# A change to a kernel

A Trainium2 kernel in raw Bass. Each change is traced through the code before it is run; then its result is given, and at the end why.

## The inputs

From the reference program:

~~~python
kernel_name = 'mk_perceiver_d1_seqx_r4_7ed362'
~~~

The reference program's inputs, by name, type and shape:

~~~text
x: float32 [1, 256, 512]
ctx_2048: float32 [1, 4096, 512]
mask_BxSx4224_bf0: bool [1, 256, 1056]
L0_xattn_wq: float32 [512, 512]
L0_xattn_wk: float32 [512, 512]
L0_xattn_wv: float32 [512, 512]
L0_xattn_wo: float32 [512, 512]
L0_attn_Wqa: float32 [512, 192]
L0_attn_g_qa: float32 [192]
L0_attn_Wqb: float32 [192, 3072]
L0_attn_Wkva: float32 [512, 192]
L0_attn_g_kva: float32 [128]
L0_attn_Wkvb: float32 [128, 4096]
L0_attn_Wo: float32 [2048, 512]
L0_ffn_router_w: float32 [512, 32]
L0_ffn_router_bias: float32 [32]
L0_ffn_w_gate: float32 [32, 512, 256]
L0_ffn_w_up: float32 [32, 512, 256]
L0_ffn_w_down: float32 [32, 256, 512]
L0_ffn_sw_gate: float32 [512, 512]
L0_ffn_sw_up: float32 [512, 512]
L0_ffn_sw_down: float32 [512, 512]
~~~

## The kernel

This version passes the check below. Parts that the changes do not touch are left out, as marked.

~~~python
from contextlib import ExitStack
import numpy as np
import concourse.bass as bass
from concourse import mybir
F32 = mybir.dt.float32
F32R = mybir.dt.float32r
ALU = mybir.AluOpType
ACT = mybir.ActivationFunctionType
AX = mybir.AxisListType.X
P = 128
T = 256
D = 512
NC = D // P
CTX = 4096
NG = CTX // 512
KEYS = CTX + T
HEADS, NOPE, ROPE, VDIM = 16, 128, 64, 128
Q_RANK, KV_RANK = 192, 128
QB = Q_RANK - P
PAIRS = HEADS // 2
E, GROUPS, TOP_GROUPS, TOP, I = 32, 8, 4, 8, 256
# ... lines 22 to 26 left out
XSCALE = 1.0 / float(np.sqrt(D))
MSCALE = float(NOPE + ROPE) ** -0.5
MASKED = -1e30
TAKEN = -3e38
T_WQ, T_WK, T_CT, T_WV, T_CN, T_WO, T_QKV, T_M = 0, 1, 2, 10, 11, 19, 20, 21
T_E = T_M + PAIRS
OFF = (0, 1280, 2304)
SLOT = 3072
X_SIZES = (1024, 1024)
Q_SIZES = (768, 768)
M_SIZES = (896, 1024)
# ... lines 38 to 52 stand in the diff
V_H = V_LN3 + 4
class Tile:
    def __init__(self, j, s):
        self.slot = s % 2
        self.loaded = (j + (s // 2 + 1)) * 16
        self.number = j * 2 + s
    def split(self, k):
        return self.number + 1 if k < 2 else self.number + (1 - T_E)
    def free(self, k):
        return self.number - 1 if k < 2 else self.number + (-1 - T_E)
def perceiver_layer(nc, x, small, wq, wk, wv, wo, ctx_t, ctx_n, w_qkv, w_rope, w_mla, w_exp, out):
    with ExitStack() as ctx:
        def sb(name, shape, dt=F32):
            return ctx.enter_context(nc.sbuf_tensor(name, shape, dt))
        def sem(name):
            return ctx.enter_context(nc.semaphore(name))
        bank = [ctx.enter_context(nc.psum_tensor(f"bank{b}", [P, 512], F32)) for b in range(8)]
        raw = sb("raw", [P, 2, SLOT])
        w_hi = sb("w_hi", [P, 2, SLOT], F32R)
        w_lo = sb("w_lo", [P, 2, SLOT], F32R)
        smalls = sb("smalls", [P, C_END])
        first_rows = sb("first_rows", [P, 2 * (D + P)])
        res = first_rows[:, :].rearrange("p (h n) -> p h n", h=2)[:, :, 0:D]
        ident = first_rows[:, D:D + P]
        zero_r = sb("zero_r", [P, P], F32R)
        xn = sb("xn", [P, 2, D])
# ... lines 79 to 104 stand in the diff
        def op(at, *shape):
            v = operands[:, at:at + int(np.prod(shape))]
            names = "abc"[:len(shape)]
            if len(shape) == 1:
                return v
# ... lines 110 to 118 stand in the diff
        kvc_hi, kvc_lo = ckr_hi[:, 0, :], ckr_lo[:, 0, :]
        kr_hi, kr_lo = ckr_hi[:, 1, :], ckr_lo[:, 1, :]
        mqk_hi, mqk_lo = op(4608, 2, 2, T), op(5632, 2, 2, T)
        mq_hi, mq_lo = mqk_hi[:, :, 0, :], mqk_lo[:, :, 0, :]
        mk_hi, mk_lo = mqk_hi[:, :, 1, :], mqk_lo[:, :, 1, :]
        mv_hi, mv_lo = op(7168, 2, 2, T), op(8192, 2, 2, T)
        mpt_hi, mpt_lo = op(9216, 2, 512), op(10240, 2, 512)
# ... lines 126 to 132 stand in the diff
        qkv_row = row(2176, 768).rearrange("p (h n) -> p h n", h=2)
        qc_row = row(640, 512).rearrange("p (h n) -> p h n", h=2)
        kvc_row = row(1408, 256).rearrange("p (h n) -> p h n", h=2)
# ... lines 136 to 158 left out
        used = [sem(f"used{k}") for k in range(3)]
        bank_full = [sem(f"bank_full{b}") for b in range(8)]
        ev_hi = sem("ev_hi")
        ev_lo = sem("ev_lo")
# ... lines 163 to 166 left out
        power_set = sem("power_set")
        var_ready = sem("var_ready")
        rstd_ready = sem("rstd_ready")
# ... lines 170 to 178 stand in the diff
        last_rope = sem("last_rope")
        rows_ready = sem("rows_ready")
        m_bias_ready = sem("m_bias_ready")
# ... lines 182 to 200 left out
        def split_hi(act, t, k, sizes, first=False):
            act.wait_ge((loaded_b if k else loaded_a)[t.slot], t.loaded)
            if not first:
                act.wait_ge(used[k], t.free(k))
            at, n = OFF[k], sizes[k]
            act.copy(w_hi[:, t.slot, at:at + n], raw[:, t.slot, at:at + n]).then_inc(hi_split[k], 1)
        def split_lo(eng, t, k, sizes):
            eng.wait_ge(hi_split[k], t.split(k))
            at, n = OFF[k], sizes[k]
            eng.tensor_tensor(w_lo[:, t.slot, at:at + n], raw[:, t.slot, at:at + n],
                              w_hi[:, t.slot, at:at + n].bitcast(F32), ALU.subtract) \
               .then_inc(lo_split[k], 1)
# ... lines 213 to 226 left out
        def out_hi(act, b, full, hi, n, rows=slice(0, P), at=0, scale=1.0):
            act.wait_ge(bank_full[b], full)
            act.activation(hi, bank[b][rows, at:at + n], ACT.Copy, scale=scale).then_inc(ev_hi, 1)
        def out_lo(dve, b, number, hi, lo, n, rows=slice(0, P), at=0):
            dve.wait_ge(ev_hi, number)
            dve.tensor_tensor(lo, bank[b][rows, at:at + n], hi.bitcast(F32), ALU.subtract) \
               .then_inc(ev_lo, 1)
        def flat(v):
            return v.rearrange("p a b -> p (a b)")
        def half(h):
            return slice(h * P, h * P + P)
        def chunks(v, b, h, rows, at, n):
            return v[rows, at:at + n, half(h)], bank[b][rows, 0:n * P].rearrange("p (c n) -> p c n", c=n)
        def half_hi(act, b, full, hi, h, n, rows=slice(0, P), at=0):
# ... lines 241 to 243 left out
        def half_lo(dve, b, number, hi, lo, h, n, rows=slice(0, P), at=0):
# ... lines 245 to 248 left out
        def tokens_hi(act, b, full, hi, h):
            for k in range(2):
                half_hi(act, b + k, full, hi, h, 2, at=2 * k)
        def tokens_lo(dve, b, number, hi, lo, h):
            for k in range(2):
                half_lo(dve, b + k, number + k, hi, lo, h, 2, at=2 * k)
# ... lines 255 to 266 left out
        def rope_keys(eng, h):
# ... lines 268 to 270 left out
            eng.tensor_tensor(kr_cos[h], raw_k, cos, ALU.mult).then_inc(kr_part, 1)
# ... lines 272 to 276 left out
            both = [P, 2, ROPE]
            eng.tensor_tensor(kr_row[:, h, :].rearrange("p (d n) -> p d n", d=2),
                              kr_cos[h].unsqueeze(1).broadcast_to(both), kr_sin[h].unsqueeze(1).broadcast_to(both),
                              ALU.add).then_inc(kr_done, 1)
        block = ctx.enter_context(nc.Block())
        @block.sync
        def _(sp):
            def load(t, src, sizes, first=False):
                for part, k, at, n in ((loaded_a, 0, 0, sizes[0]), (loaded_b, 1, sizes[0], sum(sizes[1:]))):
                    if not first:
                        sp.wait_ge(lo_split[k], t.free(k))
                    sp.dma_start(raw[:, t.slot, OFF[k]:OFF[k] + n], src[:, at:at + n]).then_inc(part[t.slot], 16)
# ... lines 289 to 296 left out
            sp.dma_start(rope_raw, w_rope[:, :, :]).then_inc(rope_w_loaded, 16)
# ... lines 298 to 314 left out
            for k, (h, at, n) in enumerate(((0, 0, 512), (1, 0, 256), (1, 256, 256))):
                sp.wait_ge(res_done, 4 + 2 * NE - 1 + k)
                sp.dma_start(out[:, h, at:at + n], res[:, h, at:at + n]).then_inc(stored, 16)
            sp.wait_ge(stored, 48)
        @block.tensor
        def _(pe):
            def product(o, a, b, start, stop, told=None):
                ins = pe.matmul(o, a[0], b[0], start=start, stop=False)
                if told is not None:
# ... lines 324 to 331 stand in the diff
                pe.wait_ge(lo_split[k], t.split(k))
            def wcols(t, at, n, rows=P):
                return w_hi[0:rows, t.slot, at:at + n], w_lo[0:rows, t.slot, at:at + n]
            def x_chunk(t, c, at=0, n=512):
                return wcols(t, OFF[c // 2] + (c % 2) * 512 + at, n)
            def transpose_half(src, h, b, ready_sem, count, told=None):
                pe.wait_ge(ready_sem, count)
                for c in range(NC):
                    ins = pe.transpose(bank[b + c // 2][:, (c % 2) * P:(c % 2) * P + P],
                                       src[:, h, c * P:c * P + P], ident)
                    if told is not None and c == 0:
                        ins.then_inc(told, 1)
                    if c % 2:
                        ins.then_inc(bank_full[b + c // 2], 1)
            def project_t(t, first_bank, told=None, split=None):
                for m in range(NC):
                    b = first_bank + m // 2
                    for c in range(NC):
                        if m == 0 and c % 2 == 0:
                            ready(t, c // 2)
                            if split is not None:
                                pe.wait_ge(ev_lo, split + c // 2)
                        ins = product(bank[b][:, (m % 2) * T:(m % 2) * T + T], x_chunk(t, c, m * P, P),
                                      (xt_hi[:, c, :], xt_lo[:, c, :]), c == 0, c == NC - 1,
                                      told if m == c == 0 else None)
                        if m == NC - 1 and c == 1:
# ... lines 358 to 379 stand in the diff
            def project_q():
                for c in range(NC):
                    if c % 2:
                        ready(Tile(0, T_WQ), c // 2)
                    else:
                        pe.wait_ge(wq_lo_split, c // 2 + 1)
                        pe.wait_ge(ev_lo, V_LN1 + 2 + c // 2)
                    for m in range(NC):
# ... lines 388 to 390 left out
                        if c == 1 and m == NC - 1:
                            ins.then_inc(used[0], 1)
# ... lines 393 to 400 left out
            for h in range(2):
                transpose_half(xn, h, 4 * h, xn_ready, h + 1)
                for _ in range(2 + 2 * h):
                    zeros(7, True)
            project_q()
            project_t(Tile(0, T_WK), 4, told=used[1])
# ... lines 407 to 423 stand in the diff
            score_group(0, 1)
# ... lines 425 to 482 stand in the diff
                pe.wait_ge(qc_ready, 2 * (h + 1))
                for c in range(2):
                    ins = pe.transpose(bank[4 + 3 * h][:, c * P:c * P + P], qc_row[:, h, c * P:c * P + P], ident)
                ins.then_inc(bank_full[4 + 3 * h], 1)
            def transpose_kv(h):
                pe.wait_ge(rows_ready, h + 1)
                pe.transpose(bank[5 + h][:, 0:P], kvc_row[:, h, :], ident)
                ins = pe.transpose(bank[5 + h][:, P:2 * P], kr_row[:, h, :], ident)
                ins.then_inc(bank_full[5 + h], 1)
            def qkv_half(h, midway):
                t = Tile(0, T_QKV)
                for c in range(NC):
                    if c % 2 == 0:
                        pe.wait_ge(ev_lo, V_LN2 + 2 * h + c // 2)
# ... lines 497 to 500 left out
                    if h == 1 and c == 1:
                        ins.then_inc(used[0], 1)
# ... lines 503 to 521 left out
            pe.wait_ge(ev_lo, V_C)
# ... lines 523 to 526 left out
            pe.wait_ge(ev_lo, V_C + 1)
# ... lines 528 to 547 left out
            def rope_scores(told=None):
                for h, at, n in ((1, 0, T), (0, T, P)):
                    for a, b in ((qr_hi, kr_hi), (qr_hi, kr_lo), (qr_lo, kr_hi)):
                        for hd in range(2):
                            rows = slice(hd * ROPE, hd * ROPE + ROPE)
                            ins = pe.matmul(bank[2 + hd][:, at:at + n], a[rows, h, :], b[rows, 0:n],
                                            start=h == 1 and a is qr_hi and b is kr_hi, stop=False,
                                            skip_group_check=True)
# ... lines 556 to 590 left out
            def pair_step(j, s, first_out=False):
# ... lines 592 to 613 left out
                normed, rope = j * 8 + 4 * s, j * 2 + (s + 2)
# ... lines 615 to 649 left out
            last = Tile(0, T_M + PAIRS - 1)
            ring = (PAIRS - 1) % 2
            def score_last():
# ... lines 653 to 661 left out
                for d in range(2):
                    for a, b in ((qr_hi, kr_hi), (qr_hi, kr_lo), (qr_lo, kr_hi)):
                        for hd in range(2):
                            h = hd ^ d
                            rows = slice(hd * ROPE, hd * ROPE + ROPE)
# ... lines 667 to 784 left out
            pe.wait_ge(ev_lo, V_H + 1)
# ... lines 786 to 799 left out
            def down_last():
                s = NE - 1
                t = Tile(0, T_E + s)
                pe.wait_ge(ev_lo, V_H + s)
                ready(t, 1)
                for h, b, at, n in ((0, 6, 0, 512), (1, 7, 0, 256), (1, 0, 256, 256)):
                    if b > 5:
                        pe.wait_ge(res_done, 2 * s + h + 1)
# ... lines 808 to 814 left out
        def _(act):
# ... lines 816 to 827 left out
            for b in range(2):
                out_hi(act, 4 + b, F45["k"], flat(k_hi[:, 2 * b:2 * b + 2, :]), 512)
            act.wait_ge(small_loaded, 16)
            act.copy(flat(rw_hi[:, :, :]), smalls[:, C_RW:C_RW + NC * E]).then_inc(consts_rounded, 1)
            act.wait_ge(rope_w_loaded, 16)
            for c in (slice(0, 2), slice(2, 4)):
                act.copy(rope_w[:, 0, c, :], rope_raw[:, c, :]).then_inc(rope_w_hi, 1)
            with act.Fori(0, NG // 2) as j:
# ... lines 836 to 880 stand in the diff
            tokens_hi(act, 4, F45["ln2"], xt_hi, 1)
            def compressed_q_hi(h):
                half_hi(act, 4 + 3 * h, (F67 if h else F45)["c"], qc_hi, h, 2)
            def compressed_kv_hi(h):
                half_hi(act, 5 + h, (F67 if h else F45)["c"], ckr_hi, h, 2)
            def rope_rows(h, g):
                b = h if g else 2 + h
                act.wait_ge(bank_full[b], (F01 if g else F23)["rope"])
                act.copy(q_raw[:, h, g * 512:g * 512 + 512], bank[b][:, :]).then_inc(q_raw_ready, 1)
# ... lines 890 to 902 left out
            def head_exps(j, s, hd):
                for i, (h, at, n) in enumerate(((1, 0, T), (0, T, P))):
# ... lines 905 to 907 left out
                    act.activation(p, p, ACT.Exp, bias=m_bias[:, k:k + 1], scale=-1.0,
                                   accum_out=m_sum[:, k:k + 1]).then_inc(m_exp, 1)
# ... lines 910 to 924 left out
            act.activation(qr_hi, bank[5][:, 0:T].rearrange("p (h n) -> p h n", h=2), ACT.Copy).then_inc(ev_hi, 1)
# ... lines 926 to 944 left out
            def last_exp(h, hd):
# ... lines 946 to 949 left out
                act.activation(p, p, ACT.Exp, bias=m_bias[:, k:k + 1], scale=-1.0,
                               accum_out=m_sum[:, k:k + 1]).then_inc(m_exp, 1)
# ... lines 952 to 1004 left out
        def _(dve):
            step = [0]
            def then(ins):
                step[0] += 1
                ins.then_inc(vec, 1)
                dve.wait_ge(vec, step[0])
# ... lines 1011 to 1017 left out
            def normalize(h, roots):
                dve.wait_ge(rstd_ready, roots)
                dve.tensor_scalar(xn[:, h, :], res[:, h, :], mean_var[:, h, 0:1], rstd[:, h:h + 1],
                                  ALU.subtract, ALU.mult).then_inc(xn_ready, 1)
            def add_to_residual(b, full, h, number):
                dve.wait_ge(bank_full[b + h], full)
                dve.tensor_tensor(res[:, h, :], bank[b + h][:, :], res[:, h, :], ALU.add) \
                   .then_inc(res_done, 1)
                dve.wait_ge(res_done, number)
# ... lines 1027 to 1042 left out
            split_pair_lo(V_Q, 2, q_hi, q_lo)
            for k in range(2):
                split_lo(dve, Tile(0, T_CT), k, X_SIZES)
            split_pair_lo(V_K, 4, k_hi, k_lo)
            dve.wait_ge(consts_rounded, 1)
            dve.tensor_tensor(flat(rw_lo[:, :, :]), smalls[:, C_RW:C_RW + NC * E],
                              flat(rw_hi[:, :, :]).bitcast(F32), ALU.subtract).then_inc(rw_split, 1)
            for k, c in enumerate((slice(0, 2), slice(2, 4))):
# ... lines 1051 to 1097 stand in the diff
                dve.tensor_scalar(xn[:, h, :], res[:, h, :], mean_var[:, h, 0:1], None, ALU.subtract) \
                   .then_inc(xn_ready, 1)
                dve.tensor_scalar(var_eps[:, h:h + 1], mean_var[:, h, 1:2], LN_EPS, None, ALU.add) \
                   .then_inc(var_ready, 1)
            def gained_q(h):
                dve.wait_ge(bank_full[2 + h], F23["qkv"])
                both = [P, 2, QB]
                dve.tensor_tensor(qc_row[:, h, 0:P], bank[2 + h][:, 0:P], smalls[:, C_GQ:C_GQ + P],
                                  ALU.mult).then_inc(qc_ready, 1)
                dve.tensor_tensor(qc_row[:, h, P:2 * P].rearrange("p (d n) -> p d n", d=2),
                                  bank[2 + h][:, P:Q_RANK].unsqueeze(1).broadcast_to(both),
                                  smalls[:, C_GQ + P:C_GQ + Q_RANK].unsqueeze(1).broadcast_to(both),
                                  ALU.mult).then_inc(qc_ready, 1)
# ... lines 1111 to 1122 left out
            def kv_rows(h):
                dve.wait_ge(rstd_ready, 5 + h)
                dve.wait_ge(kr_done, h + 1)
                dve.scalar_tensor_tensor(out=kvc_row[:, h, :], in0=qkv_row[:, h, Q_RANK:Q_RANK + KV_RANK],
                                         scalar=rstd[:, 3 + 2 * h:4 + 2 * h], in1=smalls[:, C_GKV:C_GKV + KV_RANK],
                                         op0=ALU.mult, op1=ALU.mult).then_inc(rows_ready, 1)
            def query_scales():
                roots = rstd[:, 2:6].rearrange("p (h k) -> p h k", k=2)[:, :, 0]
                then(dve.tensor_tensor(q_root[:, :], roots, rstd[:, 0:2], ALU.mult))
                dve.tensor_scalar(q_neg[:, :], q_root[:, :], -MSCALE, None, ALU.mult).then_inc(q_scale_ready, 1)
                dve.wait_ge(q_scale_ready, 1)
            def compressed_q_lo(h):
# ... lines 1135 to 1149 stand in the diff
            gained_q(0)
            scaled_rows(0)
            mean_square(0, 0)
# ... lines 1153 to 1170 left out
            def head_bias(j, s, hd):
                dve.wait_ge(bank_full[2 + hd], j * 4 + (F23["scores"] + 2 * s))
                for h, at, n in ((1, 0, T), (0, T, P)):
                    masked_scores(2 + hd, at, n, pair_probs[:, hd, at:at + n], h, 2 * hd + h)
            def head_normalize(j, s, hd):
                dve.wait_ge(m_exp, j * 8 + (4 * s + 2 * hd + 2))
                k = slice(2 * hd, 2 * hd + 2)
                dve.reciprocal(m_inv[:, k], m_sum[:, k]).then_inc(m_inv_ready, 1)
                dve.wait_ge(m_inv_ready, j * 4 + (2 * s + hd + 1))
                for h, at, n in ((1, 0, T), (0, T, P)):
                    v = pair_probs[:, hd, at:at + n]
                    dve.tensor_scalar(v, v, m_inv[:, 2 * hd + h:2 * hd + h + 1], None, ALU.mult).then_inc(m_norm, 1)
# ... lines 1183 to 1367 left out
            def last_add():
                s = NE - 1
                for h, b, full, at, n in ((0, 6, F6["moe"] + s // 2, 0, 512), (1, 7, F7["moe"] + s // 2, 0, 256),
                                          (1, 0, F01["moe"] + NE // 2, 256, 256)):
                    dve.wait_ge(bank_full[b], full)
                    dve.wait_ge(res_done, 3 + 2 * s + h)
                    dve.scalar_tensor_tensor(out=res[:, h, at:at + n], in0=bank[b][:, 0:n], scalar=weights[:, h, s:s + 1],
                                             in1=res[:, h, at:at + n], op0=ALU.mult, op1=ALU.add).then_inc(res_done, 1)
# ... lines 1376 to 1393 left out
        def _(pool):
# ... lines 1395 to 1398 left out
            pool.memset(zero_r.bitcast(F32)[:, :], 0.0).then_inc(zeroed, 1)
            pool.memset(power[:, :], -0.5).then_inc(power_set, 1)
# ... lines 1401 to 1406 stand in the diff
                root(3 + h, h, 1)
            pool.wait_ge(lo_split[1], Tile(0, T_QKV).split(1))
            split_lo(pool, Tile(0, T_M), 1, M_SIZES)
# ... lines 1410 to 1412 left out
            for pair in range(1, PAIRS):
                if pair == PAIRS // 2:
# ... lines 1415 to 1417 left out
                else:
                    pool.wait_ge(bank_full[3], F23["pt"] + 2 * (pair - 2))
# ... lines 1420 to 1422 left out
def _rope_tables():
    half = np.arange(0, ROPE, 2, dtype=np.float32) / np.float32(ROPE)
# ... lines 1425 to 1431 left out
def kernel(**inputs):
# ... lines 1433 to 1435 left out
    rows = np.zeros((P, 2, D + P), np.float32)
# ... lines 1437 to 1441 left out
    for at, table in ((C_COS, cos), (C_SIN, sin)):
# ... lines 1443 to 1470 left out
        return np.stack(np.split(w, 2, axis=axis))
# ... lines 1472 to 1490 left out
~~~

## The check

Each version is built for the chip and then run in the instruction-level simulator with its race detector on. The run must end, and the outputs must be finite and agree with the reference within bounds. A version can fail by a data race, a semaphore race, a deadlock, NaN or inf, wrong values, a read of memory that it has not written, or a refusal by the build. The simulator fills memory that was never written with NaN and refuses most reads of bytes that still belong to an earlier tile.

## Change 1, to the kernel above

~~~diff
--- before.py
+++ after.py
@@ -38,15 +38,17 @@
 E_SIZES = (1280, 1024, 768)
 C_MASK, C_COS, C_SIN, C_RW, C_BIAS, C_GQ, C_GKV, C_TIE = 0, 256, 512, 768, 896, 960, 1152, 1280
 C_END = C_TIE + 2 * GROUPS * GROUPS
-F01 = dict(ln1=1, s_even=2, s_new=6, pt_even=7, ot=11, ln2=12, rope=13, y=14, ln3=15, h_t=16, moe=16)
-F23 = dict(q=1, s_odd=2, pt_new=6, pt_odd=7, ot=11, qkv=12, rope=13, scores=14, pt=15, ln3=30, moe=30)
+F01 = dict(ln1=1, s_even=2, ln2=8, rope=9, y=10, ln3=11, h_t=12, moe=12)
+F0 = dict(s_new=6, sums=7)
+F1 = dict(tops=6, top_all=7)
+F23 = dict(q=1, s_odd=2, o=6, qkv=7, rope=8, scores=9, pt=10, ln3=25, moe=25)
 F45 = dict(ln1=1, k=2, v=3, wo=4, ln2=5, c=6)
 F4 = dict(qk=7, o_last=15, rows=16, moe=17)
 F5 = dict(rope_t=7, o=8, o_last=15, rows=16, moe=17)
-F67 = dict(pv=1, c=2, rows=11)
+F67 = dict(o=1, c=2, rows=11)
 F6 = dict(v=3, router=12, moe=13)
 F7 = dict(qk=3, score=12, moe=13)
-V_LN1, V_Q, V_K, V_V, V_PT, V_OT, V_LN2, V_C, V_M0 = 1, 5, 7, 9, 11, 29, 33, 37, 41
+V_LN1, V_Q, V_K, V_P0, V_V, V_PN, V_P1, V_OT, V_LN2, V_C, V_M0 = 1, 5, 7, 9, 12, 14, 15, 22, 26, 30, 34
 V_MLA = V_M0 + 4
 PER_PAIR = 6
 V_LN3 = V_MLA + (PAIRS - 1) * PER_PAIR + 4
@@ -79,26 +81,22 @@
         var_eps = sb("var_eps", [P, 6])
         power = sb("power", [P, 6])
         rstd = sb("rstd", [P, 6])
-        neg_max = sb("neg_max", [P, 2])
-        exp_bias = sb("exp_bias", [P, 2])
+        top_row = sb("top_row", [P, 2])
+        row_sum = sb("row_sum", [P, 2])
         weights = sb("weights", [P, 2, NE])
         xt_hi = sb("xt_hi", [P, NC, T], F32R)
         xt_lo = sb("xt_lo", [P, NC, T], F32R)
-        probs = sb("probs", [P, 2, 2, 512])
-        o_row = sb("o_row", [P, 2, D])
+        rope_raw = sb("rope_raw", [P, 4, 512])[:, :, :]
+        tops = sb("tops", [P, 4, T])
         rw_hi = sb("rw_hi", [P, NC, E], F32R)
         rw_lo = sb("rw_lo", [P, NC, E], F32R)
         stat = sb("stat", [P, 2, 6])
         mean_var = sb("mean_var", [P, 2, 2])
-        row_max = sb("row_max", [P, 2, NG + 1])
-        sums = sb("sums", [P, 2, NG + 1])
-        row_sum = sb("row_sum", [P, 2])
         row_inv = sb("row_inv", [P, 2])
         m_bias = sb("m_bias", [P, 4])
         m_sum = sb("m_sum", [P, 4])
         m_inv = sb("m_inv", [P, 4])
         rope_w = sb("rope_w", [P, 2, 4, 512], F32R)
-        rope_raw = probs[:, :, :, :].rearrange("p a b n -> p (a b) n")
         q_neg = sb("q_neg", [P, 2])
         q_root = sb("q_root", [P, 2])
         operands = sb("operands", [P, 11776], F32R)
@@ -110,9 +108,10 @@
             return v.rearrange(f"p ({' '.join(names)}) -> p {' '.join(names)}",
                                **dict(zip(names[1:], shape[1:])))
         q_hi, q_lo = op(0, NC, T), op(1024, NC, T)
-        k_hi, k_lo = op(2048, NC, T), op(3072, NC, T)
-        v_hi, v_lo = op(4096, 2, D), op(5120, 2, D)
-        pt_hi, pt_lo = op(6144, 2, 2, 512), op(8192, 2, 2, 512)
+        k_hi, k_lo = op(2064, NC, T), op(3088, NC, T)
+        v_hi, v_lo = op(4112, 2, D), op(5136, 2, D)
+        pt_hi, pt_lo = op(6272, 2, 4, T), op(8320, 2, 4, T)
+        new_pt_hi, new_pt_lo = op(10368, 2, T), op(10880, 2, T)
         ot_hi, ot_lo = op(0, NC, T), op(1024, NC, T)
         qc_hi, qc_lo = op(2048, 2, T), op(2560, 2, T)
         ckr_hi, ckr_lo = op(3072, 2, T), op(3840, 2, T)
@@ -126,7 +125,13 @@
         qr_hi, qr_lo = mpt_hi[:, :, 384:512], mpt_lo[:, :, 384:512]
         mo_hi, mo_lo = op(6656, 2, T), op(11264, 2, T)
         h_hi, h_lo = op(0, 2, 512), op(1024, 2, 512)
-        scores = sb("scores", [P, 2, KEYS])
+        score_rows = sb("score_rows", [P, 2 * KEYS])
+        scores = score_rows[:, :].rearrange("p (h n) -> p h n", h=2)
+        def by_keys(at, n):
+            return score_rows[:, at:at + n * T].rearrange("p (k t) -> p k t", t=T)
+        new_keys = by_keys(CTX * 2, 2)
+        top_pair, top, top_all = tops[:, 0:2, :], tops[:, 2, :], tops[:, 3, :]
+        total_parts = xn[:, :, :].rearrange("p h (k t) -> p (h k) t", t=T)
         def row(at, n):
             return scores[:, 0, at:at + n]
         squares = row(1664, 320), row(2944, 320)
@@ -170,9 +175,14 @@
         xn_ready = sem("xn_ready")
         s_copied = sem("s_copied")
         s_max = sem("s_max")
-        bias_ready = sem("bias_ready")
+        top_ready = sem("top_ready")
+        top_row_ready = sem("top_row_ready")
+        top_shared = sem("top_shared")
+        lowered = sem("lowered")
+        lowered_late = sem("lowered_late")
         p_ready = sem("p_ready")
-        o_ready = sem("o_ready")
+        summed = sem("summed")
+        totals = sem("totals")
         res_done = sem("res_done")
         kr_part = sem("kr_part")
         kr_done = sem("kr_done")
@@ -324,8 +334,10 @@
                     ins.then_inc(told, 1)
                 pe.matmul(o, a[0], b[1], start=False, stop=False)
                 return pe.matmul(o, a[1], b[0], start=False, stop=stop)
-            def added(o, a, b, start, stop):
-                pe.matmul(o, a[0], b[0], start=start, stop=False, skip_group_check=True)
+            def added(o, a, b, start, stop, told=None):
+                ins = pe.matmul(o, a[0], b[0], start=start, stop=False, skip_group_check=True)
+                if told is not None:
+                    ins.then_inc(told, 1)
                 pe.matmul(o, a[0], b[1], start=False, stop=False, skip_group_check=True)
                 return pe.matmul(o, a[1], b[0], start=False, stop=stop, skip_group_check=True)
             def ready(t, k):
@@ -358,22 +370,6 @@
                             ins.then_inc(used[0], 1)
                     if m % 2:
                         ins.then_inc(bank_full[b], 1)
-            def project_rows(t, a_hi, a_lo, first_bank, width=512, told=None, split=None, midway=(None, None)):
-                for h in range(2):
-                    for c in range(NC):
-                        if split is not None and c % 2 == 0:
-                            pe.wait_ge(ev_lo, split + 2 * h + c // 2)
-                        if h == 0 and c % 2 == 0:
-                            ready(t, c // 2)
-                        w = wcols(t, OFF[c // 2] + (c % 2) * width, width)
-                        ins = product(bank[first_bank + h][:, 0:width],
-                                      (a_hi[:, c, half(h)], a_lo[:, c, half(h)]), w, c == 0, c == NC - 1,
-                                      told if h == c == 0 else None)
-                        if h == 1 and c == 1:
-                            ins.then_inc(used[0], 1)
-                        if c == 1 and midway[h] is not None:
-                            midway[h]()
-                    ins.then_inc(bank_full[first_bank + h], 1)
             def zeros(b, stop):
                 pe.matmul(bank[b][:, :].rearrange("p (a b) -> p a b", a=4), zero_r[:, :],
                           zero_r[:, :].unsqueeze(1).broadcast_to([P, 4, P]), start=True, stop=stop)
@@ -407,17 +403,18 @@
             pe.wait_ge(ev_lo, V_Q + 1)
             def score_group(j, s):
                 t = Tile(j, T_CT + s)
-                for h in range(2):
-                    b = 2 * (s % 2) + h
+                for pair in range(2):
+                    b = 2 * (s % 2) + pair
                     if not isinstance(j, int):
-                        pe.wait_ge(s_copied, j * 4 + (2 * s + h - 3))
+                        pe.wait_ge(s_copied, j * 4 + (2 * s + pair - 3))
                     for c in range(NC):
-                        if h == 0 and c % 2 == 0:
+                        if pair == 0 and c % 2 == 0:
                             ready(t, c // 2)
-                        ins = product(bank[b][:, :], (q_hi[:, c, half(h)], q_lo[:, c, half(h)]),
-                                      x_chunk(t, c), c == 0, c == NC - 1,
-                                      used[1] if h == c == 0 else None)
-                        if h == 1 and c == 1:
+                        for k in range(2):
+                            ins = added(bank[b][:, k * T:k * T + T], x_chunk(t, c, (2 * pair + k) * P, P),
+                                        (q_hi[:, c, :], q_lo[:, c, :]), c == k == 0, c == NC - 1,
+                                        used[1] if pair == c == k == 0 else None)
+                        if pair == 1 and c == 1:
                             ins.then_inc(used[0], 1)
                     ins.then_inc(bank_full[b], 1)
             score_group(0, 0)
@@ -425,58 +422,114 @@
             with pe.Fori(1, NG // 2) as j:
                 score_group(j, 0)
                 score_group(j, 1)
-            for h in range(2):
-                pe.wait_ge(s_copied, 2 * (NG - 2) + h + 1)
-                for c in range(NC):
-                    ins = product(bank[h][:, 0:T], (q_hi[:, c, half(h)], q_lo[:, c, half(h)]),
-                                  (k_hi[:, c, :], k_lo[:, c, :]), c == 0, c == NC - 1,
-                                  used[1] if h == c == 0 else None)
-                ins.then_inc(bank_full[h], 1)
-            project_rows(Tile(0, T_WV), xt_hi, xt_lo, 4)
-            def transpose_probs(ring, exps, blocks=4, told=None):
+            pe.wait_ge(s_copied, 2 * (NG - 2) + 1)
+            for c in range(NC):
+                for k in range(2):
+                    ins = added(bank[0][:, k * T:k * T + T], (k_hi[:, c, half(k)], k_lo[:, c, half(k)]),
+                                (q_hi[:, c, :], q_lo[:, c, :]), c == k == 0, c == NC - 1,
+                                used[1] if c == k == 0 else None)
+            ins.then_inc(bank_full[0], 1)
+            def transpose_tops():
+                pe.wait_ge(top_ready, 1)
                 for h in range(2):
-                    pe.wait_ge(p_ready, exps + (h + 1))
-                    for k in range(blocks):
-                        ins = pe.transpose(bank[2 * ring + h][:, k * P:k * P + P],
-                                           probs[:, ring, h, k * P:k * P + P], ident)
-                        if told is not None and h == k == 0:
-                            ins.then_inc(told, 1)
-                    ins.then_inc(bank_full[2 * ring + h], 1)
-            def times_values(ring, t, number, last=False, midway=None):
+                    ins = pe.transpose(bank[1][:, half(h)], top[:, half(h)], ident)
+                ins.then_inc(bank_full[1], 1)
+            def share_tops():
+                pe.wait_ge(top_row_ready, 1)
                 for h in range(2):
-                    pe.wait_ge(ev_lo, number + h)
+                    ins = pe.transpose(bank[1][:, T + h * P:T + h * P + P],
+                                       top_row[:, h:h + 1].broadcast_to([P, P]), ident)
+                ins.then_inc(bank_full[1], 1)
+            def project_values():
+                t = Tile(0, T_WV)
+                for h in range(2):
+                    for c in range(NC):
+                        if h == 0 and c % 2 == 0:
+                            ready(t, c // 2)
+                        ins = product(bank[4 + h][:, :], (xt_hi[:, c, half(h)], xt_lo[:, c, half(h)]),
+                                      x_chunk(t, c), c == 0, c == NC - 1)
+                        if h == 1 and c == 1:
+                            ins.then_inc(used[0], 1)
+                        if h == 0 and c == 1:
+                            transpose_tops()
+                    ins.then_inc(bank_full[4 + h], 1)
+                    if h == 0:
+                        share_tops()
+            project_values()
+            out_banks = 6, 7, 2, 3
+            def context_chunk(t, k, m):
+                return x_chunk(t, k, m * P, P)
+            def times_first():
+                t = Tile(0, T_CN)
+                for k in range(4):
+                    pe.wait_ge(ev_lo, V_P0 + min(k, 2))
+                    if k % 2 == 0:
+                        ready(t, k // 2)
+                    for m in range(NC):
+                        ins = product(bank[out_banks[m]][:, 0:T], context_chunk(t, k, m),
+                                      (pt_hi[:, 0, k, :], pt_lo[:, 0, k, :]), k == 0, False,
+                                      used[1] if k == m == 0 else None)
+                    if k == 1:
+                        ins.then_inc(used[0], 1)
+                ins.then_inc(used[1], 1)
+            def times_new():
+                pe.wait_ge(ev_lo, V_PN)
+                for k in range(2):
+                    for m in range(NC):
+                        product(bank[out_banks[m]][:, 0:T], (v_hi[:, k, m * P:m * P + P], v_lo[:, k, m * P:m * P + P]),
+                                (new_pt_hi[:, k, :], new_pt_lo[:, k, :]), False, False)
+            def times_context(j, s):
+                t = Tile(j, T_CN + s)
+                pe.wait_ge(ev_lo, j * 2 + (V_P1 + s - 1))
+                for k in range(4):
+                    if k % 2 == 0:
+                        ready(t, k // 2)
+                    for m in range(NC):
+                        ins = product(bank[out_banks[m]][:, 0:T], context_chunk(t, k, m),
+                                      (pt_hi[:, s % 2, k, :], pt_lo[:, s % 2, k, :]), False, False)
+                    if k == 1:
+                        ins.then_inc(used[0], 1)
+                ins.then_inc(used[1], 1)
+            def transpose_totals():
+                pe.wait_ge(totals, 2)
+                for h in range(2):
+                    ins = pe.transpose(bank[0][:, half(h)], total_parts[:, 0, half(h)], ident)
+                ins.then_inc(bank_full[0], 1)
+            def times_last():
+                s = NG - 1
+                t = Tile(0, T_CN + s)
+                pe.wait_ge(ev_lo, V_P1 + s - 1)
+                for m in range(NC):
+                    if m == NC - 1:
+                        transpose_totals()
                     for k in range(4):
-                        if h == 0 and k % 2 == 0:
+                        if m == 0 and k % 2 == 0:
                             ready(t, k // 2)
-                        ins = product(bank[6 + h][:, :], (pt_hi[:, ring, h, k * P:k * P + P],
-                                                          pt_lo[:, ring, h, k * P:k * P + P]),
-                                      x_chunk(t, k), False, last and k == 3)
-                        if h == 1 and k == 1:
+                        ins = product(bank[out_banks[m]][:, 0:T], context_chunk(t, k, m),
+                                      (pt_hi[:, s % 2, k, :], pt_lo[:, s % 2, k, :]), False, k == 3)
+                        if m == NC - 1 and k == 1:
                             ins.then_inc(used[0], 1)
-                            if midway is not None:
-                                midway()
-                    if last:
-                        ins.then_inc(bank_full[6 + h], 1)
-                if not last:
-                    ins.then_inc(used[1], 1)
-            transpose_probs(1, 0, blocks=2, told=used[1])
-            transpose_probs(0, 2)
-            for h in range(2):
-                pe.wait_ge(ev_lo, V_PT + h)
-                for k in range(2):
-                    product(bank[6 + h][:, :], (pt_hi[:, 1, h, k * P:k * P + P], pt_lo[:, 1, h, k * P:k * P + P]),
-                            (v_hi[:, k, :], v_lo[:, k, :]), k == 0, False)
+                    ins.then_inc(bank_full[out_banks[m]], 1)
+            times_first()
+            times_new()
             with pe.Fori(0, NG // 2 - 1) as j:
-                transpose_probs(1, j * 4 + 4)
-                times_values(0, Tile(j, T_CN), j * 4 + (V_PT + 2))
-                transpose_probs(0, j * 4 + 6)
-                times_values(1, Tile(j, T_CN + 1), j * 4 + (V_PT + 4))
-            transpose_probs(1, 2 * NG)
-            times_values(0, Tile(0, T_CN + 6), V_PT + 14)
-            times_values(1, Tile(0, T_CN + 7), V_PT + 16, last=True,
-                         midway=lambda: transpose_half(o_row, 0, 0, o_ready, 1))
-            project_rows(Tile(0, T_WO), ot_hi, ot_lo, 4, told=used[1], split=V_OT,
-                         midway=(lambda: transpose_half(o_row, 1, 2, o_ready, 2), None))
+                times_context(j, 1)
+                times_context(j, 2)
+            times_last()
+            def project_out():
+                t = Tile(0, T_WO)
+                for h in range(2):
+                    for c in range(NC):
+                        if h == 0:
+                            pe.wait_ge(ev_lo, V_OT + c)
+                            if c % 2 == 0:
+                                ready(t, c // 2)
+                        ins = product(bank[4 + h][:, :], (ot_hi[:, c, half(h)], ot_lo[:, c, half(h)]),
+                                      x_chunk(t, c), c == 0, c == NC - 1, used[1] if h == c == 0 else None)
+                        if h == 1 and c == 1:
+                            ins.then_inc(used[0], 1)
+                    ins.then_inc(bank_full[4 + h], 1)
+            project_out()
             def rest(k):
                 return slice(k * QB, k * QB + QB)
             def transpose_q(h):
@@ -836,45 +889,51 @@
                 for s in range(2):
                     for k in range(2):
                         split_hi(act, Tile(j, T_CT + s + 1), k, X_SIZES)
-                    for h in range(2):
-                        b = 2 * s + h
+                    for pair in range(2):
+                        b = 2 * s + pair
                         act.wait_ge(bank_full[b], j + (F01["s_even"] if s == 0 else F23["s_odd"]))
-                        act.copy(scores[:, h, bass.ds(j * 1024 + s * 512, 512)], bank[b][:, :]) \
+                        act.copy(score_rows[:, bass.ds(j * 2048 + (s * 1024 + pair * 512), 512)], bank[b][:, :]) \
                            .then_inc(s_copied, 1)
-            for h in range(2):
-                act.wait_ge(bank_full[h], F01["s_new"])
-                act.copy(scores[:, h, CTX:KEYS], bank[h][:, 0:T]).then_inc(s_copied, 1)
             for k in range(2):
                 split_hi(act, Tile(0, T_CN), k, X_SIZES)
-            def exps(ring, at, n, sum_at):
-                for h in range(2):
-                    act.activation(probs[:, ring, h, 0:n], scores[:, h, at], ACT.Exp, bias=exp_bias[:, h:h + 1],
-                                   scale=XSCALE, accum_out=sums[:, h, sum_at]).then_inc(p_ready, 1)
-            def probs_hi(ring, full, n=512):
-                for h in range(2):
-                    out_hi(act, 2 * ring + h, full, pt_hi[:, ring, h, 0:n], n)
-            act.wait_ge(bias_ready, 1)
-            exps(1, slice(CTX, KEYS), T, slice(NG, NG + 1))
-            exps(0, slice(0, 512), 512, slice(0, 1))
+            act.wait_ge(bank_full[0], F0["s_new"])
+            act.copy(flat(new_keys), bank[0][:, :]).then_inc(s_copied, 1)
+            def exps(v):
+                act.activation(v, v, ACT.Exp, scale=XSCALE).then_inc(p_ready, 1)
+            def probs_hi(ps, hi, v):
+                act.wait_ge(p_ready, ps)
+                act.activation(hi, v, ACT.Copy).then_inc(ev_hi, 1)
+            for i, (at, n) in enumerate(((0, 1), (1, 1), (2, 2))):
+                act.wait_ge(lowered, i + 1)
+                v = score_rows[:, at * T:(at + n) * T]
+                exps(v)
+                probs_hi(i + 1, flat(pt_hi[:, 0, at:at + n, :]), v)
+            act.copy(top_all, bank[1][:, T:2 * T]).then_inc(top_shared, 1)
             for b in range(2):
                 out_hi(act, 4 + b, F45["v"], v_hi[:, b, :], 512)
-            probs_hi(1, F23["pt_new"], T)
-            exps(1, slice(512, 1024), 512, slice(1, 2))
-            probs_hi(0, F01["pt_even"])
-            with act.Fori(0, NG // 2 - 1) as j:
-                for s in range(2):
-                    exps(s, bass.ds(j * 1024 + (s + 2) * 512, 512), 512, bass.ds(j * 2 + (s + 2), 1))
-                    probs_hi(1 - s, j + (F23["pt_odd"] if s == 0 else F01["pt_even"] + 1))
-                    for k in range(2):
-                        split_hi(act, Tile(j, T_CN + s + 1), k, X_SIZES)
-            probs_hi(1, F23["pt_odd"] + 3)
-            for s in (NG - 1, NG):
-                for k in range(2):
-                    split_hi(act, Tile(0, T_CN + s), k, X_SIZES)
-            tokens_hi(act, 0, F01["ot"], ot_hi, 0)
+            act.wait_ge(lowered, 4)
+            exps(flat(new_keys))
+            probs_hi(4, flat(new_pt_hi[:, :, :]), flat(new_keys))
+            split_hi(act, Tile(0, T_CN + 1), 0, X_SIZES)
+            act.wait_ge(lowered, 5)
+            exps(score_rows[:, 1024:2048])
+            probs_hi(5, flat(pt_hi[:, 1, :, :]), score_rows[:, 1024:2048])
+            split_hi(act, Tile(0, T_CN + 1), 1, X_SIZES)
+            for g in range(2, NG):
+                t = Tile(0, T_CN + g)
+                v = score_rows[:, g * 1024:g * 1024 + 1024]
+                act.wait_ge(lowered_late, g - 1)
+                exps(v)
+                split_hi(act, t, 0, X_SIZES)
+                act.wait_ge(used[1], t.free(1))
+                probs_hi(g + 4, flat(pt_hi[:, g % 2, :, :]), v)
+                split_hi(act, t, 1, X_SIZES)
+            for k in range(2):
+                split_hi(act, Tile(0, T_WO), k, X_SIZES)
+            for c, (b, full) in enumerate(((6, F67["o"]), (7, F67["o"]), (2, F23["o"]), (3, F23["o"]))):
+                out_hi(act, b, full, ot_hi[:, c, :], T)
             for k in range(2):
                 split_hi(act, Tile(0, T_QKV), k, Q_SIZES)
-            tokens_hi(act, 2, F23["ot"], ot_hi, 1)
             split_hi(act, Tile(0, T_M), 0, M_SIZES)
             tokens_hi(act, 0, F01["ln2"], xt_hi, 0)
             split_hi(act, Tile(0, T_M), 1, M_SIZES)
@@ -1051,47 +1110,77 @@
                 dve.wait_ge(rope_w_hi, k + 1)
                 dve.tensor_tensor(rope_w[:, 1, c, :], rope_raw[:, c, :], rope_w[:, 0, c, :].bitcast(F32),
                                   ALU.subtract).then_inc(rope_w_lo, 1)
+            dve.memset(top_pair, TAKEN).then_inc(s_max, 1)
             with dve.Fori(0, NG // 2) as j:
                 for s in range(2):
                     for k in range(2):
                         split_lo(dve, Tile(j, T_CT + s + 1), k, X_SIZES)
-                    for h in range(2):
-                        dve.wait_ge(s_copied, j * 4 + (2 * s + h + 1))
-                        dve.tensor_reduce(row_max[:, h, bass.ds(j * 2 + s, 1)],
-                                          scores[:, h, bass.ds(j * 1024 + s * 512, 512)], AX, ALU.max) \
+                    for pair in range(2):
+                        n = 2 * s + pair + 1
+                        dve.wait_ge(s_copied, j * 4 + n)
+                        dve.wait_ge(s_max, j * 4 + n)
+                        dve.tensor_tensor(flat(top_pair), flat(top_pair),
+                                          score_rows[:, bass.ds(j * 2048 + (s * 1024 + pair * 512), 512)], ALU.max) \
                            .then_inc(s_max, 1)
-            for h in range(2):
-                dve.wait_ge(s_copied, 2 * NG + h + 1)
-                dve.tensor_reduce(row_max[:, h, NG:NG + 1], scores[:, h, CTX:KEYS], AX, ALU.max) \
-                   .then_inc(s_max, 1)
-            dve.wait_ge(s_max, 2 * NG + 2)
-            then(dve.tensor_reduce(neg_max[:, :], row_max[:, :, :], AX, ALU.max, negate=True))
-            dve.tensor_scalar(exp_bias[:, :], neg_max[:, :], XSCALE, None, ALU.mult).then_inc(bias_ready, 1)
             for k in range(2):
                 split_lo(dve, Tile(0, T_CN), k, X_SIZES)
+            dve.wait_ge(bank_full[0], F0["s_new"])
+            dve.wait_ge(s_max, 2 * NG + 1)
+            dve.tensor_tensor(flat(top_pair), flat(top_pair), bank[0][:, :], ALU.max).then_inc(s_max, 1)
+            dve.wait_ge(s_max, 2 * NG + 2)
+            dve.tensor_tensor(top, top_pair[:, 0, :], top_pair[:, 1, :], ALU.max).then_inc(top_ready, 1)
+            dve.wait_ge(bank_full[1], F1["tops"])
+            dve.tensor_reduce(top_row[:, :], bank[1][:, 0:T].rearrange("p (h k) -> p h k", h=2), AX, ALU.max) \
+               .then_inc(top_row_ready, 1)
+            def lower(v, n):
+                both = [P, n, T]
+                dve.tensor_tensor(v, v, bank[1][:, T:2 * T].unsqueeze(1).broadcast_to(both), ALU.subtract) \
+                   .then_inc(lowered, 1)
+            def probs_lo(number, hi, lo, v):
+                dve.wait_ge(ev_hi, number)
+                dve.tensor_tensor(lo, v, hi.bitcast(F32), ALU.subtract).then_inc(ev_lo, 1)
+            def first_lo(i, at, n):
+                probs_lo(V_P0 + i, pt_hi[:, 0, at:at + n, :], pt_lo[:, 0, at:at + n, :], by_keys(at * T, n))
+            dve.wait_ge(bank_full[1], F1["top_all"])
+            lower(by_keys(0, 1), 1)
+            lower(by_keys(T, 1), 1)
+            first_lo(0, 0, 1)
+            lower(by_keys(2 * T, 2), 2)
+            first_lo(1, 1, 1)
+            first_lo(2, 2, 2)
+            dve.wait_ge(s_copied, 2 * NG + 1)
+            lower(new_keys, 2)
+            lower(by_keys(1024, 4), 4)
             for b in range(2):
                 out_lo(dve, 4 + b, V_V + b, v_hi[:, b, :], v_lo[:, b, :], 512)
-            def probs_lo(ring, number, n=512):
-                for h in range(2):
-                    out_lo(dve, 2 * ring + h, number + h, pt_hi[:, ring, h, 0:n], pt_lo[:, ring, h, 0:n], n)
-            probs_lo(1, V_PT, T)
-            probs_lo(0, V_PT + 2)
+            probs_lo(V_PN, new_pt_hi[:, :, :], new_pt_lo[:, :, :], new_keys)
+            split_lo(dve, Tile(0, T_CN + 1), 0, X_SIZES)
+            probs_lo(V_P1, pt_hi[:, 1, :, :], pt_lo[:, 1, :, :], by_keys(1024, 4))
+            split_lo(dve, Tile(0, T_CN + 1), 1, X_SIZES)
             with dve.Fori(0, NG // 2 - 1) as j:
-                for s in range(2):
-                    probs_lo(1 - s, j * 4 + (V_PT + 4 + 2 * s))
-                    for k in range(2):
-                        split_lo(dve, Tile(j, T_CN + s + 1), k, X_SIZES)
-            probs_lo(1, V_PT + 16)
-            for s in (NG - 1, NG):
-                for k in range(2):
-                    split_lo(dve, Tile(0, T_CN + s), k, X_SIZES)
-            dve.wait_ge(p_ready, 2 * (NG + 1))
-            then(dve.tensor_reduce(row_sum[:, :], sums[:, :, :], AX, ALU.add))
-            then(dve.reciprocal(row_inv[:, :], row_sum[:, :]))
-            def normalize_output(h):
-                dve.wait_ge(bank_full[6 + h], F67["pv"])
-                dve.tensor_scalar(o_row[:, h, :], bank[6 + h][:, :], row_inv[:, h:h + 1], None, ALU.mult) \
-                   .then_inc(o_ready, 1)
+                for s in (2, 3):
+                    t = Tile(j, T_CN + s)
+                    split_lo(dve, t, 0, X_SIZES)
+                    probs_lo(j * 2 + (V_P1 + s - 1), flat(pt_hi[:, s % 2, :, :]), flat(pt_lo[:, s % 2, :, :]),
+                             score_rows[:, bass.ds(j * 2048 + s * 1024, 1024)])
+                    split_lo(dve, t, 1, X_SIZES)
+            for k in range(2):
+                split_lo(dve, Tile(0, T_WO), k, X_SIZES)
+            def total_rows():
+                dve.wait_ge(summed, NG)
+                dve.tensor_tensor(total_parts[:, 0:2, :], total_parts[:, 0:2, :], total_parts[:, 2:4, :], ALU.add) \
+                   .then_inc(totals, 1)
+                dve.wait_ge(totals, 1)
+                dve.tensor_tensor(total_parts[:, 0, :], total_parts[:, 0, :], total_parts[:, 1, :], ALU.add) \
+                   .then_inc(totals, 1)
+                dve.wait_ge(bank_full[0], F0["sums"])
+                then(dve.tensor_reduce(row_sum[:, :], bank[0][:, 0:T].rearrange("p (h k) -> p h k", h=2), AX, ALU.add))
+                then(dve.reciprocal(row_inv[:, :], row_sum[:, :]))
+            def add_attended(h):
+                dve.wait_ge(bank_full[4 + h], F45["wo"])
+                dve.scalar_tensor_tensor(out=res[:, h, :], in0=bank[4 + h][:, :], scalar=row_inv[:, h:h + 1],
+                                         in1=res[:, h, :], op0=ALU.mult, op1=ALU.add).then_inc(res_done, 1)
+                dve.wait_ge(res_done, h + 1)
             def center(h):
                 then(dve.bn_stats(stat[:, h, :], res[:, h, :]))
                 then(dve.bn_aggr(mean_var[:, h, :], stat[:, h, :]))
@@ -1135,15 +1224,14 @@
                 half_lo(dve, 4 + 3 * h, V_C + h, qc_hi, qc_lo, h, 2)
             def compressed_kv_lo(h):
                 half_lo(dve, 5 + h, V_C + 2 + h, ckr_hi, ckr_lo, h, 2)
-            normalize_output(0)
-            tokens_lo(dve, 0, V_OT, ot_hi, ot_lo, 0)
-            normalize_output(1)
-            split_lo(dve, Tile(0, T_QKV), 0, Q_SIZES)
-            tokens_lo(dve, 2, V_OT + 2, ot_hi, ot_lo, 1)
-            split_lo(dve, Tile(0, T_QKV), 1, Q_SIZES)
-            add_to_residual(4, F45["wo"], 0, 1)
+            total_rows()
+            for c, b in enumerate((6, 7, 2, 3)):
+                out_lo(dve, b, V_OT + c, ot_hi[:, c, :], ot_lo[:, c, :], T)
+            for k in range(2):
+                split_lo(dve, Tile(0, T_QKV), k, Q_SIZES)
+            add_attended(0)
             center(0)
-            add_to_residual(4, F45["wo"], 1, 2)
+            add_attended(1)
             tokens_lo(dve, 0, V_LN2, xt_hi, xt_lo, 0)
             center(1)
             tokens_lo(dve, 4, V_LN2 + 2, xt_hi, xt_lo, 1)
@@ -1401,6 +1489,28 @@
             pool.wait_ge(power_set, 1)
             for h in range(2):
                 root(h + 1, h, 1)
+            def lower(g):
+                v = by_keys(g * 1024, 4)
+                pool.tensor_tensor(v, v, top_all.unsqueeze(1).broadcast_to([P, 4, T]), ALU.subtract) \
+                    .then_inc(lowered_late, 1)
+            def add_up(g):
+                pool.wait_ge(p_ready, g + 4)
+                pool.wait_ge(summed, g)
+                pool.tensor_tensor(total_parts, total_parts, by_keys(g * 1024, 4), ALU.add).then_inc(summed, 1)
+            pool.wait_ge(top_shared, 1)
+            pool.wait_ge(s_copied, 2 * NG)
+            lower(2)
+            lower(3)
+            pool.wait_ge(p_ready, 5)
+            pool.tensor_tensor(total_parts, by_keys(0, 4), by_keys(1024, 4), ALU.add).then_inc(summed, 1)
+            lower(4)
+            pool.wait_ge(summed, 1)
+            pool.tensor_tensor(total_parts[:, 0:2, :], total_parts[:, 0:2, :], new_keys, ALU.add).then_inc(summed, 1)
+            for g in range(2, NG - 3):
+                lower(g + 3)
+                add_up(g)
+            for g in range(NG - 3, NG):
+                add_up(g)
             pool.wait_ge(lo_split[0], Tile(0, T_QKV).split(0))
             split_lo(pool, Tile(0, T_M), 0, M_SIZES)
             for h in range(2):
~~~

### Trace

1. The diff, hunk by hunk.
 - Constants: F01 loses `s_new`, `pt_even`, `ot`; F0, F1 and F23 `o` appear; the V_ numbers move (V_P0=9, V_V=12, V_PN=14, V_P1=15, V_OT=22, V_LN2=26, V_M0=34).
 - Buffers: `neg_max`, `exp_bias`, `probs`, `o_row`, `row_max`, `sums` go; `top_row`, `tops`, own `rope_raw` come; `operands` stays at 11776 with k, v, pt moved and `new_pt` added.
 - `scores` becomes a view of `score_rows`, held keys-by-tokens; `total_parts` is a view of `xn`.
 - Semaphores: `bias_ready`, `o_ready` go; seven come.
 - PE: scores transposed, tops, values, attention into banks 6, 7, 2, 3, totals in bank 0, output projection.
 - ACT: copies, exps, splits. DVE: running maximum, lowering, splits, row sums. Pool: late lowering and totals.

2. Space. Removed floats per partition: 2+2+2048+1024+18+18+2 = 3114. Added: 2+2+2048+1024 = 3076. The total shrinks. In `operands`, q is 0..2048, k 2064..4112, v 4112..6160 (k_lo 3088+1024=4112, v_lo 5136+1024=6160), pt 6272..10368, new_pt 10368..11392, below 11776. No overlap. `ot` at 0..2048 overwrites q, dead after the scores; overlaps of later views such as `qc` at 2048 lie over k, also read before.

3. Bank counts. Bank 0: ln1=1, s_even 2..5 over four trips, `s_new`=6, sums=7, ln2=8. Bank 1: ln1=1, 2..5, `tops`=6, `top_all`=7, ln2=8. Banks 2, 3: q=1, s_odd 2..5, o=6, qkv=7. Banks 6, 7: o=1, c=2. Banks 4, 5: k=2, v=3, wo=4, ln2=5. All agree with the increments printed.

4. ev counts. V_K 7 and 8; `first_lo` 9, 10, 11; V_V 12, 13; new 14; group 1 is 15; groups 2..7 are 16..21; ot 22..25; ln2 26. ACT issues hi in this order: three first ones, two values, new, group 1, groups. DVE loop: `j * 2 + (V_P1 + s - 1)`, j=0, s=2 gives 16, j=2, s=3 gives 21. Matched. PE `times_context(j,1)` waits `j*2+15`, j=2, s=2 waits 20; `times_last` waits 15+6=21. Matched.

5. Are the score writes ordered with bank reuse? `score_group(j,s)` pair p waits `s_copied` ≥ 4j+2s+p-3: j=1, s=0, p=0 needs 1, the copy of bank 0. Good. The new-key product into bank 0 waits `2*(NG-2)+1` = 13: the copies of the last even group are 13 and 14. `transpose_tops` into bank 1 needs copy 14; it waits `top_ready`, which follows `s_max` 18, whose chain waits `s_copied` 16. Ordered.

6. Accumulation flags in one bank: `added` with start at c==k==0 only; the second half (k=1) begins with cleared bits, so it overwrites, as the Trainium skill's PSUM page says for disjoint columns. Both 256-column halves use all 128 partitions. Correct. `out_banks` use columns 0..255 of separate banks, start at k==0 per bank; start applies in `product` only to the first matmul. Good.

7. Bank 0 has ACT copying (`s_new`) and DVE maximum reading at once: ACT waits `bank_full[0]`≥6 and `act.copy(flat(new_keys), bank[0][:, :])`; DVE waits `bank_full[0]`≥6 and `s_max` 17, then `dve.tensor_tensor(flat(top_pair), flat(top_pair), bank[0][:, :], ALU.max)`. Is there an order between them? DVE's only waits are `bank_full[0]`, `s_max` ≥ 17 and, before, `split_lo` for T_CN, on `hi_split` that ACT raises before its copy. `s_copied` 17 is waited only later, before `lower(new_keys, 2)`. ACT waits nothing of DVE. Both read one bank on all quadrants, and nothing orders them. The PSUM page counts read against read by two engines on one bank × quadrant as a collision on the chip. Whether the check's detector counts two reads is the question; the menu's race entry names a PSUM bank conflict.

8. Does passing code elsewhere have ACT and DVE reading a bank together? `out_hi` on ACT and `out_lo` on DVE are serialised by `ev_hi`. In the old text the maximum read `scores`, after `s_copied`. Old `probs_lo` also waited. So the printed passing code always orders them, and it does not settle whether the detector flags reads.

9. Bank 1: DVE `lower` reads columns 256..511, with ACT `act.copy(top_all, bank[1][:, T:2 * T])`. ACT's copy comes after `lowered` 3 and `p_ready` 3. DVE's `lower(new_keys, 2)` and `lower(by_keys(1024, 4), 4)` come after `first_lo(2...)`, which needs `ev_hi` 11, raised just before the ACT copy. Nothing orders these two lowers against that copy: a second unordered pair of reads of bank 1. Both operands of `lower`: one SBUF, one PSUM, legal.

10. `transpose_tops` writes columns 0..255 of bank 1; `share_tops` writes 256..511 after `top_row_ready`, raised by DVE's reduce of the first half. Ordered. PE's next write to bank 1 is ln2, after `xn_ready`, well behind.

11. Banks 2 and 3 for attention: last s_odd copies are 15, 16; `times_first` waits `ev_lo` 9, behind `s_max` 18. Closed. Bank 0 totals: `totals` 2 follows `summed` 8, which follows the new-key add; the `s_new` readers are done by then.

12. Softmax data. `top_row[p,h]` broadcast and transposed gives out[i, p]=top of token h*128+p, for all key partitions i. Reduce of `top` transposed over keys is per token. Correct. `exp` with XSCALE on lowered scores equals the old form. Row sums: `total_parts` of [P,4,T], folded to [P,T], transposed, reduced over 128 partitions. Correct; `add_attended` multiplies by `row_inv` after the projection, linear.

13. Pool: `xn` is overwritten by `total_parts`; ln1 transposes are finished before the scores. `lower(4)` after `p_ready` 5 writes group 4, unrelated. `summed`: group 0+1 →1, new →2, groups 2..7 wait g and reach 8; `total_rows` waits NG=8. `lowered_late` g-1 for g=2 is 1. p_ready: groups g at g+4, so 6 for g=2. Matched.

14. ACT overwriting `pt_hi` ring g%2: waits `used[1]` ≥ `t.free(1)`, number 11+g-1. `times_first` adds one at its start for T_CT+.. and one at its end; earlier tiles increment at the next stage's start: the new-key matmul clears T_CT+7, `times_first` start clears T_WV. Then `used[1]` after `times_first` is one more, 11+1 tiles =12 = free for g=2. Closed. DVE writes of `pt_lo` follow `ev_hi`. The final tile is released by `project_out`'s told.

15. `exps` in place by ACT, and Pool reading `score_rows`, DVE reading: reads only; no rewrite until `row(...)` views after `total_rows`. `new_keys` lowered by DVE waits `s_copied` 17. Closed.

16. Weighing: counts, spaces, bits and data agree. The two unordered pairs of reads, in bank 0 and in bank 1, are the only remaining exposure. In bank 0 both engines are released by the same `bank_full[0]` and each reads 512 columns, so overlap is likely on any schedule: ACT has only its splits ahead, DVE only the matching ones. The forecast is a PSUM bank conflict, with doubt about whether the detector counts reads against reads.

Verdict before the run: it fails with a data race (chance of passing: 36 in 100).

### Result

The version failed with a data race.

~~~text
PsumBankConflict: PSUM bank conflict (core 0): DVE READ(bank0) and the earlier Activation READ(bank0) both use PSUM bank 0, partitions 0-31, and nothing orders them: the earlier instruction is Activation instruction #54 and engine DVE is only synchronized with Activation instructions through #53.
Prior Instruction I-2217 : ACT TensorCopy wait:S[bank_full0]>=6 out=[dt.float32@score_rows_set+8192:[[8704, 128], [1, 512]]] in=[dt.float32@bank0_set:[[512, 128], [1, 512]]]  update:S[s_copied]++1
Current Instruction I-2835 : DVE TensorTensor wait:S[s_max]>=17 out=[dt.float32@tops_set:[[1024, 128], [1, 512]]] in=[dt.float32@tops_set:[[1024, 128], [1, 512]], dt.float32@bank0_set:[[512, 128], [1, 512]]] op=AluOpType.max  update:S[s_max]++1
~~~

## Trying a fix

Step 7 found it: I-2217, ACT's `s_new` copy, and I-2835, DVE's maximum behind `s_max` 17, both read bank 0 unordered. Step 9's pair in bank 1 needs the same cure: DVE must await `s_copied` 17 and, before `lower(new_keys, 2)`, `top_shared` 1.

~~~diff
--- before.py
+++ after.py
@@ -1125,5 +1125,5 @@
             for k in range(2):
                 split_lo(dve, Tile(0, T_CN), k, X_SIZES)
-            dve.wait_ge(bank_full[0], F0["s_new"])
+            dve.wait_ge(s_copied, 2 * NG + 1)
             dve.wait_ge(s_max, 2 * NG + 1)
             dve.tensor_tensor(flat(top_pair), flat(top_pair), bank[0][:, :], ALU.max).then_inc(s_max, 1)
@@ -1149,5 +1149,5 @@
             first_lo(1, 1, 1)
             first_lo(2, 2, 2)
-            dve.wait_ge(s_copied, 2 * NG + 1)
+            dve.wait_ge(top_shared, 1)
             lower(new_keys, 2)
             lower(by_keys(1024, 4), 4)
~~~

`s_copied` 17 is raised by the bank 0 copy itself and `top_shared` 1 by the bank 1 copy, so each DVE read now follows ACT's. No cycle arises: the first copy needs only earlier splits and PE's product, the second only `lowered` 3 and its exps. No count or space changes, and `lower(new_keys, 2)` stays behind `s_copied` 17. The main doubt is a further fault hidden in this large change or in left-out lines. Chance of passing: 77 in 100.

The patched version passed the check.

The run confirms both added orders together; neither hunk was run alone, and the patched version was not run on a chip. The patch cures both bank faults, giving up only the overlap of the maximum with ACT's bank 0 copy and of the last two lowers with ACT's bank 1 copy; DVE's wait for `ev_hi` 11 was already behind ACT's first three exps. "each DVE read now follows ACT's" is too wide: DVE's first three lowers read bank 1 before that copy, which waits for `lowered` 3.

## Why change 1 failed

Two engines on one PSUM bank and quadrant must be ordered, even read against read; the message and the Trainium skill's PSUM page both say so. Before the change ACT alone read the new-key scores from banks 0 and 1: the maximum read its copy in `scores`, after the copy's `s_copied` count.

Results on a chip can be wrong: that page measured ScalarE reads against VectorE reads raising `PSUM_COLLISION` and returning wrong data when they overlap. Whether these two would overlap is not run.

The trace in hindsight. The forecast was right. Step 7 decided it, naming the exact pair and the missing order. Its list of DVE's waits omits the loop's `s_copied` counts up to 16, which do not help because the new-key copy is the 17th.

The result settles the doubt in steps 7 and 8: the checker does count two reads. The "menu" that step 7 cites is not in the check as printed, which names a data race but no PSUM bank conflict.

Step 9's second fault, in bank 1, follows from the printed code though no run reported it; the patched version orders it too. Step 9's "a second unordered pair" and step 16's "two unordered pairs" are miscounts: one pair in bank 0 and two in bank 1, the copy against each of two lowers, make three. Its "overlap is likely on any schedule" was a guess; the message needs only missing order.

Step 14 first gives the count at the start of `times_first` to "T_CT+.."; it belongs to T_WV, as the same step then says, and the total of 12 stands. Step 15's "no rewrite" rests partly on left-out lines, such as where `q_raw` lies.

To carry over. When a change lets two engines access the same PSUM bank and quadrant, look for a chain of waits, direct or through other engines, that puts one access after the end of the other. A shared `bank_full` count orders both after PE but not against each other, and two reads still need that order.
